# A change to a kernel

A Trainium2 kernel in Tile for eight cores. Each change is traced through the code before it is run; then its result is given, and at the end why.

## The inputs

From the reference program:

~~~python
kernel_name = 'mk_conv_seq_d2_conv_nchw256_6929dd'
~~~

The reference program's inputs, by name, type and shape, before any split over the cores:

~~~text
x: bfloat16 [4, 256, 64, 64]
L0_conv_Wq: bfloat16 [64, 256]
L0_conv_bq: bfloat16 [64]
L0_conv_Wk: bfloat16 [64, 256]
L0_conv_bk: bfloat16 [64]
L0_conv_Wv: bfloat16 [64, 256]
L0_conv_bv: bfloat16 [64]
L0_conv_Wo: bfloat16 [256, 64]
L0_conv_bo: bfloat16 [256]
L0_conv_gamma: bfloat16 [1]
L1_conv_Wq: bfloat16 [32, 256]
L1_conv_bq: bfloat16 [32]
L1_conv_Wk: bfloat16 [32, 256]
L1_conv_bk: bfloat16 [32]
L1_conv_Wv: bfloat16 [256, 256]
L1_conv_bv: bfloat16 [256]
L1_conv_gamma: bfloat16 [1]
~~~

## The kernel

This version passes the check below.

~~~python
import concourse.bass as bass
import concourse.tile as tile
from concourse import mybir
from concourse.libnrt import PhysicalAddress, get_dma_mask_from_physical, logical_to_physical_core_id
_DT = mybir.dt
_AF = mybir.ActivationFunctionType
_ALU = mybir.AluOpType
_AX = mybir.AxisListType
_GROUPS = [10, 9, 7, 4, 2]
_CH = [4, 4, 4, 3, 1]
_NCH = len(_CH)
def input_shard_spec():
    return {"x": (("core_a", "core_b"), None, None, None)}
def _phys(arm, rank):
    base = arm.logical - arm.logical % 8
    return logical_to_physical_core_id(base + rank, arm.node_id_4, trn_type="TRN2")
def _mask(arm, rank):
    return get_dma_mask_from_physical(arm.pa.phys, _phys(arm, rank))
def kernel(tc, ins, outs):
    nc = tc.nc
    bf, f16, f32 = _DT.bfloat16, _DT.float16, _DT.float32
    POOL, SP = mybir.EngineType.Pool, mybir.EngineType.SP
    g = lambda n: ins[n]
    out = outs[0].rearrange("b (t p) h w -> b p t (h w)", p=128)
    PE, ACT, DVE = mybir.EngineType.PE, mybir.EngineType.Activation, mybir.EngineType.DVE
    RO = bass.bass_isa.ReduceOp
    with (
        tc.sbuf_pool(name="const", bufs=1) as cp,
        tc.sbuf_pool(name="ework", bufs=25) as ep,
        tc.sbuf_pool(name="small", bufs=4) as sp,
        tc.sbuf_pool(name="vw", bufs=2) as vp,
    ):
        X = cp.tile([128, 2, 4096], bf, name="X")
        ST = cp.tile([128, 2], f32, name="ST")
        SR = cp.tile([128, 2], f32, name="SR")
        XT = [cp.tile([128, 512], f16, name=f"XT{i}") for i in range(2)]
        RX = [cp.tile([128, 512], f16, name=f"RX{i}") for i in range(2)]
        ORX = [cp.tile([128, 7, 2, 128 * n], bf, name=f"ORX{i}") for i, n in enumerate(_CH)]
        OUT = [cp.tile([128, 2, 128 * n], bf, name=f"OUT{i}") for i, n in enumerate(_CH)]
        NR = cp.tile([128, 64], f32, name="NR")
        SS = cp.tile([128, 64], f32, name="SS")
        Wt = cp.tile([128, 64], f32, name="Wt")
        ACC = cp.tile([128, 1024], f32, name="ACC")
        QV = cp.tile([128, 8192], f16, name="QV", tag="QV")
        Q0 = QV[:, 0:4096]
        V0 = QV[:, 4096:8192].bitcast(f32).rearrange("p (t c) -> p t c", c=64)
        K0 = cp.tile([128, 2, 512], f16, name="K0")
        WqT = cp.tile([128, 2, 128], bf, name="WqT")
        WkT = cp.tile([128, 2, 64], bf, name="WkT")
        WvT = cp.tile([128, 2, 64], bf, name="WvT")
        WvT1 = cp.tile([128, 2, 256], bf, name="WvT1")
        Wq1T = cp.tile([128, 2, 128], bf, name="Wq1T")
        Wk1T = cp.tile([128, 2, 64], bf, name="Wk1T")
        WoT = cp.tile([128, 256], f16, name="WoT")
        GH = cp.tile([128, 448], f16, name="GH")
        GL = cp.tile([128, 192], f16, name="GL")
        GF = cp.tile([64, 192], f32, name="GF")
        B1 = cp.tile([128, 4], f32, name="B1")
        Q1 = cp.tile([128, 2048], f16, name="Q1")
        K1 = cp.tile([128, 2048], f16, name="K1")
        V1 = cp.tile([128, 32, 258], bf, name="V1")
        with (
            tc.collective(
                replica_groups=[list(range(8))],
                shared_outs=[SR[:], RX[0][:], RX[1][:], *[o[:] for o in ORX]], sems=3 + _NCH,
            ) as cc,
            tc.psum_pool(name="psum", bufs=1, reuse_waits="tile") as pp,
            tc.manual_schedule(engines={PE, ACT, DVE, SP}),
        ):
            def ps(dtype=f32, n=1024):
                return pp.tile([128, n], dtype, name="ps", tag="ps", bufs=3)
            def acc_tile(i):
                return pp.tile([128, 512], f32, name=f"acc{i}", tag=f"acc{i}", bufs=1)
            h = nc.sync.partition_id() % 2
            xv = g("x")[0].rearrange("(t p) h w -> p t (h w)", p=128)
            W = cp.tile([128, 256], bf, name="Wqk")
            SA = cp.tile([128, 1], bf, name="SA")
            col = lambda n: g(n)[:].rearrange("(p o) -> p o", o=1)
            nc.scalar.dma_start(out=W[0:64, :], in_=g("L0_conv_Wq")[:, :])
            nc.scalar.dma_start(out=W[64:128, :], in_=g("L0_conv_Wk")[:, :])
            nc.scalar.dma_start(out=SA[64:128, :], in_=col("L0_conv_bk"))
            nc.scalar.dma_start(out=SA[0:64, :], in_=col("L0_conv_bq"))
            warm = sp.tile([128, 1], f32, name="warm")
            nc.vector.memset(warm[:], 0.0)
            nc.scalar.activation(warm[:], warm[:], _AF.Exp)
            for half in range(2):
                off = h * 2048 if half == 0 else (1 - h) * 2048
                for c in range(2):
                    for ct in range(2):
                        nc.sync.dma_start(
                            out=X[:, ct, half * 2048 + c * 1024 : half * 2048 + (c + 1) * 1024],
                            in_=xv[:, ct, bass.ds(off + c * 1024, 1024)],
                        )
            Wv = cp.tile([64, 256], bf, name="Wv")
            nc.sync.dma_start(out=Wv[:], in_=g("L0_conv_Wv")[:, :])
            SB = cp.tile([128, 8], bf, name="SB")
            SF0 = cp.tile([128, 2], f32, name="SF0")
            SF = cp.tile([128, 8], f32, name="SF")
            ident = cp.tile([128, 128], bf, name="ident")
            nc.gpsimd.memset(ident[:], 0.0)
            nc.gpsimd.affine_select(
                out=ident[:], in_=ident[:], compare_op=_ALU.not_equal, fill=1.0, base=0,
                pattern=[[-1, 128]], channel_multiplier=1,
            )
            BV = cp.tile([128, 64], bf, name="BV")
            nc.gpsimd.dma_start(out=BV[:], in_=g("L0_conv_bv")[:].partition_broadcast(128))
            nc.vector.memset(SB[:], 0.0)
            for r in (0, 64):
                nc.vector.memset(SB[r + 32 : r + 34, 1:2], 1.0)
                nc.vector.memset(SB[r + 32 : r + 33, 1:2], 256.0)
                nc.gpsimd.dma_start(out=SB[r : r + 32, 0:1], in_=col("L1_conv_bq"))
                nc.gpsimd.dma_start(out=SB[r : r + 32, 1:2], in_=col("L1_conv_bk"))
            nc.gpsimd.dma_start(out=SB[:, 2:4], in_=g("L0_conv_bo")[:].rearrange("(t p) -> p t", p=128))
            nc.gpsimd.dma_start(out=SB[:, 4:6], in_=g("L1_conv_bv")[:].rearrange("(t p) -> p t", p=128))
            nc.gpsimd.dma_start(out=SB[:, 6:7], in_=g("L0_conv_gamma")[:].partition_broadcast(128))
            nc.gpsimd.dma_start(out=SB[:, 7:8], in_=g("L1_conv_gamma")[:].partition_broadcast(128))
            Wo = cp.tile([128, 2, 64], bf, name="Wo")
            nc.sync.dma_start(out=Wo[:], in_=g("L0_conv_Wo")[:, :].rearrange("(t p) c -> p t c", p=128))
            W1 = cp.tile([64, 256], bf, name="W1")
            nc.sync.dma_start(out=W1[0:32, :], in_=g("L1_conv_Wq")[:, :])
            nc.sync.dma_start(out=W1[32:64, :], in_=g("L1_conv_Wk")[:, :])
            Wv1 = cp.tile([128, 2, 256], bf, name="Wv1")
            nc.sync.dma_start(out=Wv1[:], in_=g("L1_conv_Wv")[:, :].rearrange("(t p) c -> p t c", p=128))
            g0, g1 = SF[:, 6:7], SF[:, 7:8]
            for ct in range(2):
                p = ps(bf, 256)
                nc.tensor.transpose(p[:, 0:128], W[:, ct * 128 : (ct + 1) * 128], ident[:])
                nc.vector.tensor_copy(WkT[:, ct, :], p[:, 64:128])
                nc.scalar.copy(WqT[:, ct, 0:64], p[:, 0:64])
                nc.scalar.copy(WqT[:, ct, 64:128], p[:, 0:64])
            turn = [0]
            def scratch(dtype=f32):
                turn[0] ^= 1
                s = acc_tile(turn[0])[:]
                return s if dtype == f32 else s.bitcast(dtype)
            def kproj(ch):
                p = scratch()
                for ct in range(2):
                    for s in range(2):
                        nc.tensor.matmul(
                            p[64 * s : 64 * s + 64, :], WkT[:, ct, :],
                            X[:, ct, ch * 1024 + s * 512 : ch * 1024 + s * 512 + 512],
                            start=ct == 0, stop=ct == 1,
                        )
                yield
                if ch == 0:
                    b = ps(n=2)
                    for o in range(2):
                        for r in (0, 64):
                            nc.tensor.matmul(b[r : r + 64, o : o + 1], ident[:, 64 * o : 64 * o + 64], SA[:], start=True, stop=True)
                    nc.vector.tensor_copy(SF0[:], b[:])
                nc.vector.tensor_scalar(K0[:, ch, :], p, SF0[:, 1:2], None, op0=_ALU.add)
            def qproj(c):
                p = scratch()
                for ct in range(2):
                    nc.tensor.matmul(p, WqT[:, ct, :], X[:, ct, c * 512 : (c + 1) * 512], start=ct == 0, stop=ct == 1)
                yield
                nc.scalar.activation(Q0[:, c * 512 : (c + 1) * 512], p, _AF.Identity, bias=SF0[:, 0:1])
            def wvt():
                p = scratch(bf)
                for ct in range(2):
                    nc.tensor.transpose(p[:, ct * 64 : ct * 64 + 64], Wv[:, ct * 128 : (ct + 1) * 128], ident[0:64, 0:64])
                yield
                nc.scalar.copy(WvT[:].rearrange("p a b -> p (a b)"), p[:, 0:128])
            def vproj(t0):
                p = scratch()
                for k in range(8):
                    for ct in range(2):
                        nc.tensor.matmul(
                            p[:, k * 64 : k * 64 + 64], X[:, ct, (t0 + k) * 128 : (t0 + k + 1) * 128], WvT[:, ct, :],
                            start=ct == 0, stop=ct == 1,
                        )
                yield
                nc.vector.tensor_tensor(
                    V0[:, t0 : t0 + 8, :], p.rearrange("p (k c) -> p k c", k=8),
                    BV[:].unsqueeze(1).to_broadcast([128, 8, 64]), op=_ALU.add,
                )
            def prep0():
                nc.vector.memset(Wq1T[:], 0.0)
                nc.vector.memset(Wk1T[:], 0.0)
                nc.vector.memset(V1[:, :, 256:257], 1.0)
                nc.vector.tensor_copy(SF[:], SB[:])
            def prep_a(ct):
                p = scratch(bf)
                nc.tensor.transpose(p[:, 0:64], W1[:, ct * 128 : (ct + 1) * 128], ident[0:64, 0:64])
                for et in range(2):
                    nc.tensor.transpose(p[:, 128 + et * 128 : 256 + et * 128], Wv1[:, et, ct * 128 : (ct + 1) * 128], ident[:])
                nc.tensor.transpose(p[0:64, 512:640], Wo[:, ct, :], ident[:])
                yield
                for r in (0, 64):
                    nc.scalar.copy(Wq1T[:, ct, r : r + 32], p[:, 0:32])
                nc.scalar.copy(Wk1T[:, ct, 0:32], p[:, 32:64])
                nc.scalar.copy(WvT1[:, ct, :], p[:, 128:384])
                nc.scalar.activation(WoT[0:64, ct * 128 : (ct + 1) * 128], p[0:64, 512:640], _AF.Identity, scale=g0[0:64])
                if ct == 1:
                    nc.sync.dma_start(out=WoT[64:128, :], in_=WoT[0:64, :])
            def prep_b():
                p = scratch()
                for ct in range(2):
                    nc.tensor.matmul(p[0:64, 0:128], Wo[:, ct, :], Wq1T[:, ct, :], start=ct == 0, stop=ct == 1)
                for ct in range(2):
                    nc.tensor.matmul(p[0:64, 128:192], Wo[:, ct, :], Wk1T[:, ct, :], start=ct == 0, stop=ct == 1)
                for ct in range(2):
                    nc.tensor.matmul(p[0:64, 192:448], Wo[:, ct, :], WvT1[:, ct, :], start=ct == 0, stop=ct == 1)
                yield
                nc.scalar.activation(GF[:], p[0:64, 0:192], _AF.Identity, scale=g0[0:64])
                nc.scalar.activation(GH[0:64, :], p[0:64, 0:448], _AF.Identity, scale=g0[0:64])
                nc.sync.dma_start(out=GH[64:128, :], in_=GH[0:64, :])
            def prep_c():
                p = scratch()
                for ct in range(2):
                    nc.tensor.matmul(p[:, 0:1], Wq1T[:, ct, :], SB[:, 2 + ct : 3 + ct], start=ct == 0, stop=ct == 1)
                for r in range(2):
                    for ct in range(2):
                        nc.tensor.matmul(p[64 * r : 64 * r + 64, 1:2], Wk1T[:, ct, :], SB[:, 2 + ct : 3 + ct], start=ct == 0, stop=ct == 1)
                for et in range(2):
                    for ct in range(2):
                        nc.tensor.matmul(p[:, 2 + et : 3 + et], WvT1[:, ct, et * 128 : et * 128 + 128], SB[:, 2 + ct : 3 + ct], start=ct == 0, stop=ct == 1)
                yield
                nc.vector.tensor_tensor(GL[0:64, :], GF[:], GH[0:64, 0:192], op=_ALU.subtract)
                nc.sync.dma_start(out=GL[64:128, :], in_=GL[0:64, :])
                nc.vector.scalar_tensor_tensor(B1[:, 0:2], p[:, 0:2], g0, SF[:, 0:2], op0=_ALU.mult, op1=_ALU.add)
                nc.vector.scalar_tensor_tensor(B1[:, 2:4], p[:, 2:4], g0, SF[:, 4:6], op0=_ALU.mult, op1=_ALU.add)
                nc.vector.tensor_scalar(B1[:, 2:4], B1[:, 2:4], g1, None, op0=_ALU.mult)
                nc.vector.scalar_tensor_tensor(B1[:, 2:4], SF[:, 2:4], g0, B1[:, 2:4], op0=_ALU.mult, op1=_ALU.add)
            est = {}
            eps = {}
            def energy0(c):
                t, ch = c // 2, c % 2
                p = eps[c] = ps()
                for s in range(2):
                    nc.tensor.matmul(
                        p[:, s * 512 : (s + 1) * 512], Q0[64 * s : 64 * s + 64, t * 128 : (t + 1) * 128],
                        K0[64 * s : 64 * s + 64, ch, :], start=True, stop=True,
                    )
            def softmax0(c):
                e = est[c] = ep.tile([128, 1024], f16, name="E", tag="E")
                p = eps.pop(c)
                nc.vector.tensor_reduce(NR[:, c : c + 1], p[:], op=_ALU.max, axis=_AX.X, negate=True)
                nc.scalar.activation(e[:], p[:], _AF.Exp, bias=NR[:, c : c + 1], accum_out=SS[:, c : c + 1])
            state = {}
            class Group:
                def __init__(self, t0, t1, first):
                    self.t0, self.t1, self.first = t0, t1, first
                    self.nb, self.sl = t1 - t0, slice(2 * t0, 2 * t1)
                    self.acc = None
                def s0(self):
                    gm = sp.tile([128, 1], f32, name="gm")
                    nc.vector.tensor_reduce(gm[:], NR[:, self.sl], op=_ALU.min, axis=_AX.X, negate=True)
                    if not self.first:
                        nc.vector.tensor_tensor(gm[:], gm[:], state["M"][:], op=_ALU.max)
                    self.mr = sp.tile([128, 1], f32, name="mr")
                    nc.gpsimd.partition_all_reduce(self.mr[:], gm[:], 128, RO.max)
                def s1(self):
                    self.nm = sp.tile([128, 1], f32, name="nm")
                    nc.vector.tensor_scalar(self.nm[:], self.mr[:], -1.0, None, op0=_ALU.mult)
                    nc.scalar.activation(Wt[:, self.sl], NR[:, self.sl], _AF.Exp, bias=self.nm[:], scale=-1.0)
                    self.vw = vp.tile([128, 10, 2, 64], f16, name="vw")
                    if not self.first:
                        self.al = sp.tile([128, 1], f32, name="al")
                        nc.scalar.activation(self.al[:], state["M"][:], _AF.Exp, bias=self.nm[:])
                def s2(self, a, b):
                    n = b - a
                    nc.vector.tensor_tensor(
                        self.vw[:, a:b, :, :],
                        V0[:, self.t0 + a : self.t0 + b, :].unsqueeze(2).to_broadcast([128, n, 2, 64]),
                        Wt[:, 2 * (self.t0 + a) : 2 * (self.t0 + b)].rearrange("p (t c) -> p t c", c=2)
                        .unsqueeze(3).to_broadcast([128, n, 2, 64]),
                        op=_ALU.mult,
                    )
                def s3(self):
                    gw = sp.tile([128, 20], f32, name="gw")
                    gs = sp.tile([128, 1], f32, name="gs")
                    nc.vector.tensor_tensor(gw[:, 0 : 2 * self.nb], Wt[:, self.sl], SS[:, self.sl], op=_ALU.mult)
                    nc.vector.tensor_reduce(gs[:], gw[:, 0 : 2 * self.nb], op=_ALU.add, axis=_AX.X)
                    if not self.first:
                        S2 = sp.tile([128, 1], f32, name="S2")
                        nc.vector.scalar_tensor_tensor(S2[:], state["S"][:], self.al[:], gs[:], op0=_ALU.mult, op1=_ALU.add)
                        gs = S2
                    state["M"], state["S"] = self.mr, gs
                def av(self, j):
                    if j == 0:
                        self.acc = [acc_tile(0), acc_tile(1)]
                    e, ch = est.pop(2 * self.t0 + j), j % 2
                    for s in range(2):
                        nc.tensor.matmul(
                            self.acc[ch][64 * s : 64 * s + 64, :], self.vw[:, j // 2, ch, :],
                            e[:, s * 512 : (s + 1) * 512], start=j < 2, stop=j >= 2 * self.nb - 2,
                        )
                def s4(self):
                    for ch in range(2):
                        a = ACC[:, ch * 512 : (ch + 1) * 512]
                        if self.first:
                            nc.vector.tensor_copy(a, self.acc[ch][:])
                        else:
                            nc.vector.scalar_tensor_tensor(a, a, self.al[:], self.acc[ch][:], op0=_ALU.mult, op1=_ALU.add)
            todo = {}
            def at(c, f, *a):
                todo.setdefault(c, []).append((f, a))
            def start(f, *a):
                r = f(*a)
                if r is not None:
                    next(r)
                    flying.append(r)
            def finish():
                while flying:
                    for _ in flying.pop(0):
                        pass
            flying = []
            extra = [
                (qproj, 1), (wvt,), (prep0,), (vproj, 0), (prep_a, 0), (qproj, 2), (prep_a, 1), (vproj, 8), (prep_b,),
                (qproj, 3), (prep_c,), (vproj, 16), (qproj, 4), (vproj, 24), (qproj, 5), (qproj, 6), (qproj, 7),
            ]
            for i, e in enumerate(extra):
                at(i + 1, start, *e)
            start(kproj, 0)
            start(qproj, 0)
            finish()
            energy0(0)
            start(kproj, 1)
            finish()
            energy0(1)
            groups = []
            t0 = 0
            for n in _GROUPS:
                groups.append(Group(t0, t0 + n, t0 == 0))
                t0 += n
            ready = {}
            for G in groups[:-1]:
                cl = 2 * G.t1 - 1
                at(cl, G.s0)
                at(cl + 1, G.s1)
                m = (G.nb + 1) // 2
                at(cl + 2, G.s2, 0, m)
                at(cl + 3, G.s2, m, G.nb)
                at(cl + 3, G.s3)
                ready[cl + 3] = G
            avq, done = [], []
            def avs(n):
                for _ in range(n):
                    if not avq or done:
                        return
                    G, j = avq.pop(0)
                    G.av(j)
                    if j == 2 * G.nb - 1:
                        done.append(G)
            for c in range(64):
                if c + 2 < 64:
                    energy0(c + 2)
                softmax0(c)
                finish()
                if done:
                    done.pop().s4()
                avs(2 if c % 2 or c >= 44 else 1)
                for f, a in todo.pop(c, []):
                    f(*a)
                if c in ready:
                    G = ready.pop(c)
                    avq += [(G, j) for j in range(2 * G.nb)]
            L = groups[-1]
            L.s0()
            for c in sorted(todo):
                for f, a in todo[c]:
                    f(*a)
            for c in sorted(ready):
                G = ready[c]
                avq += [(G, j) for j in range(2 * G.nb)]
            while avq or done:
                if done:
                    done.pop().s4()
                avs(8)
            def kx(cs):
                p = ps()
                for i, c in enumerate(cs):
                    for ct in range(2):
                        for hf in range(2):
                            jc = hf * 4 + c
                            nc.tensor.matmul(
                                p[64 * hf : 64 * hf + 64, i * 512 : (i + 1) * 512], Wk1T[:, ct, :],
                                X[:, ct, jc * 512 : (jc + 1) * 512], start=ct == 0, stop=False,
                            )
                return p
            def qx(cs):
                p = ps()
                for i, c in enumerate(cs):
                    for ct in range(2):
                        nc.tensor.matmul(
                            p[:, i * 512 : (i + 1) * 512], Wq1T[:, ct, :], X[:, ct, c * 512 : (c + 1) * 512],
                            start=ct == 0, stop=False,
                        )
                return p
            def att(jc):
                s = jc % 2
                return (XT if jc < 4 else RX)[jc % 4 // 2][64 * s : 64 * s + 64, :], slice(64 * s, 64 * s + 64)
            def ka(p, cs, hf):
                for w, last in ((GH, False), (GL, True)):
                    for i, c in enumerate(cs):
                        a, r = att(hf * 4 + c)
                        nc.tensor.matmul(
                            p[64 * hf : 64 * hf + 64, i * 512 : (i + 1) * 512], w[r, 128:192], a, start=False, stop=last
                        )
            def qa(p, cs):
                for w, last in ((GH, False), (GL, True)):
                    for i, c in enumerate(cs):
                        a, r = att(c)
                        nc.tensor.matmul(p[:, i * 512 : (i + 1) * 512], w[r, 0:128], a, start=False, stop=last)
            def qevac(p, cs):
                nc.scalar.activation(Q1[:, cs[0] * 512 : (cs[-1] + 1) * 512], p[:], _AF.Identity, bias=B1[:, 0:1])
            kp01 = kx((0, 1))
            L.s1()
            L.s2(0, L.nb)
            L.s3()
            nc.gpsimd.partition_all_reduce(ST[:, 1:2], state["S"][:], 128, RO.add)
            nc.vector.tensor_copy(ST[:, 0:1], L.nm[:])
            for j in range(2 * L.nb):
                L.av(j)
            L.s4()
            qp01 = qx((0, 1))
            kp23 = kx((2, 3))
            nmask = {}
            def swap(dst, src, sem):
                for arm in tc.SwitchCoreId([POOL]):
                    rank = arm.logical % 8
                    pa = PhysicalAddress.from_phys(_phys(arm, rank ^ 1), node_id=arm.node_id_4)
                    m = _mask(arm, rank ^ 1)
                    nmask[sem] = bin(m).count("1")
                    cc.remote_dma(
                        dst, src, remote_sem=cc.sems[sem], pid=pa.pnc, routing_id=pa.rid, dma_engine_mask=m
                    )
            def swapped(dst, sem):
                cc.wait_inc(cc.sems[sem], nmask[sem], acquire=[dst])
            swap(SR[:], ST[:], 0)
            swapped(SR[:], 0)
            fo = sp.tile([128, 8], f32, name="fo")
            nc.vector.tensor_tensor(fo[:, 0:1], ST[:, 0:1], SR[:, 0:1], op=_ALU.min)
            nc.scalar.activation(fo[:, 1:2], ST[:, 0:1], _AF.Exp, bias=fo[:, 0:1], scale=-1.0)
            nc.scalar.activation(fo[:, 2:3], SR[:, 0:1], _AF.Exp, bias=fo[:, 0:1], scale=-1.0)
            nc.vector.tensor_tensor(fo[:, 3:4], fo[:, 1:2], ST[:, 1:2], op=_ALU.mult)
            nc.vector.scalar_tensor_tensor(fo[:, 4:5], SR[:, 1:2], fo[:, 2:3], fo[:, 3:4], op0=_ALU.mult, op1=_ALU.add)
            nc.vector.reciprocal(fo[:, 5:6], fo[:, 4:5])
            nc.vector.tensor_tensor(fo[:, 6:7], fo[:, 5:6], fo[:, 1:2], op=_ALU.mult)
            nc.vector.tensor_scalar(XT[0][:], ACC[:, 0:512], fo[:, 6:7], None, op0=_ALU.mult)
            nc.scalar.activation(XT[1][:], ACC[:, 512:1024], _AF.Identity, scale=fo[:, 6:7])
            swap(RX[0][:], XT[0][:], 1)
            swap(RX[1][:], XT[1][:], 2)
            swapped(RX[0][:], 1)
            swapped(RX[1][:], 2)
            def send(c):
                for arm in tc.SwitchCoreId([POOL]):
                    rank = arm.logical % 8
                    if rank:
                        pa = PhysicalAddress.from_phys(_phys(arm, 0), node_id=arm.node_id_4)
                        cc.remote_dma(
                            ORX[c][:, rank - 1, :, :], OUT[c][:], remote_sem=cc.sems[3 + c],
                            pid=pa.pnc, routing_id=pa.rid, dma_engine_mask=_mask(arm, 0),
                        )
            def write(c):
                i0 = 128 * sum(_CH[:c])
                n = 128 * _CH[c]
                for arm in tc.SwitchCoreId([POOL, SP]):
                    rank = arm.logical % 8
                    if rank == 0:
                        for r in range(8):
                            if r == 1:
                                k = sum(
                                    bin(get_dma_mask_from_physical(_phys(arm, q), arm.pa.phys)).count("1")
                                    for q in range(1, 8)
                                )
                                cc.wait_inc(cc.sems[3 + c], k, acquire=[ORX[c][:]])
                            src = OUT[c][:] if r == 0 else ORX[c][:, r - 1, :, :]
                            lo = (r % 2) * 2048 + i0
                            nc.sync.dma_start(out=out[r // 2][:, :, lo : lo + n], in_=src)
            RES = cp.tile([128, 2, 2048], f32, name="RES", tag="QV")
            def res1(c, ct):
                a, r = att(c)
                p = acc_tile(ct)[:]
                nc.tensor.matmul(p, WoT[r, ct * 128 : (ct + 1) * 128], a, start=True, stop=True)
                sl = slice(c * 512, (c + 1) * 512)
                nc.vector.scalar_tensor_tensor(RES[:, ct, sl], p, B1[:, 2 + ct : 3 + ct], X[:, ct, sl], op0=_ALU.add, op1=_ALU.add)
            def vproj1(jc):
                a, r = att(jc)
                p = ps()
                for k in range(4):
                    j = jc * 4 + k
                    for ct in range(2):
                        nc.tensor.matmul(
                            p[:, k * 256 : (k + 1) * 256], X[:, ct, j * 128 : (j + 1) * 128], WvT1[:, ct, :],
                            start=k % 2 == 0 and ct == 0, stop=False,
                        )
                for k in range(4):
                    o = p[:, k * 256 : (k + 1) * 256]
                    nc.tensor.matmul(o, a[:, k * 128 : (k + 1) * 128], GH[r, 192:448], start=False, stop=k % 2 == 1)
                nc.scalar.activation(
                    V1[:, jc * 4 : jc * 4 + 4, 0:256], p[:].rearrange("p (k c) -> p k c", k=4), _AF.Identity, scale=g1
                )
            mxt = {}
            def rmax(u):
                ib, k = u // 4, u % 4
                if k == 0:
                    mxt[ib] = sp.tile([128, 4], f32, name="mx")
                p = ps()
                for hf in range(2):
                    r = slice(64 * hf, 64 * hf + 64)
                    nc.tensor.matmul(
                        p[:, hf * 512 : (hf + 1) * 512], Q1[r, ib * 128 : (ib + 1) * 128],
                        K1[r, k * 512 : (k + 1) * 512], start=True, stop=True,
                    )
                nc.vector.tensor_reduce(mxt[ib][:, k : k + 1], p[:], op=_ALU.max, axis=_AX.X)
                if k == 3:
                    nm = sp.tile([128, 1], f32, name="nm1")
                    hl = sp.tile([128, 2], f16, name="hl")
                    nc.vector.tensor_reduce(nm[:], mxt[ib][:], op=_ALU.max, axis=_AX.X, negate=True)
                    nc.vector.tensor_scalar(hl[:, 0:1], nm[:], 1.0 / 256, None, op0=_ALU.mult)
                    nc.vector.scalar_tensor_tensor(hl[:, 1:2], hl[:, 0:1], -256.0, nm[:], op0=_ALU.mult, op1=_ALU.add)
                    for r in (32, 96):
                        for q in range(2):
                            nc.sync.dma_start(out=Q1[r + q : r + q + 1, ib * 128 : (ib + 1) * 128], in_=hl[:, q : q + 1])
            ex = {}
            def expo(k):
                ig, jq = k // 4, k % 4
                e = ex[k] = ep.tile([128, 8, 128], bf, name="E1", tag="E")
                p = ps()
                for q in range(4):
                    for hf in range(2):
                        r = slice(64 * hf, 64 * hf + 64)
                        nc.tensor.matmul(
                            p[:, (hf * 4 + q) * 128 : (hf * 4 + q + 1) * 128],
                            K1[r, (4 * jq + q) * 128 : (4 * jq + q + 1) * 128], Q1[r, ig * 128 : (ig + 1) * 128],
                            start=True, stop=True,
                        )
                nc.scalar.activation(e[:].rearrange("p a b -> p (a b)"), p[:], _AF.Exp)
            acc1 = {}
            def av1(k):
                ig, jq = k // 4, k % 4
                e = ex.pop(k)
                if jq == 0:
                    acc1[ig] = acc_tile(ig % 2)
                for b in range(8):
                    nc.tensor.matmul(
                        acc1[ig][:, 0:257], e[:, b, :], V1[:, b // 4 * 16 + 4 * jq + b % 4, 0:257],
                        start=jq == 0 and b == 0, stop=jq == 3 and b == 7,
                    )
            ons = {}
            def norm1(ig):
                rs = sp.tile([128, 1], f32, name="rs")
                on = ons[ig] = sp.tile([128, 256], bf, name="on")
                nc.vector.reciprocal(rs[:], acc1[ig][:, 256:257])
                nc.scalar.activation(on[:], acc1[ig][:, 0:256], _AF.Identity, scale=rs[:])
            def fin1(ig):
                on = ons.pop(ig)
                p = acc1.pop(ig)[:, 320:448].bitcast(bf)
                for ct in range(2):
                    nc.tensor.transpose(p[:, ct * 128 : (ct + 1) * 128], on[:, ct * 128 : (ct + 1) * 128], ident[:])
                c = next(i for i in range(_NCH) if ig < sum(_CH[: i + 1]))
                b = ig - sum(_CH[:c])
                nc.vector.tensor_tensor(
                    OUT[c][:, :, b * 128 : (b + 1) * 128],
                    p.rearrange("p (t n) -> p t n", t=2), RES[:, :, ig * 128 : (ig + 1) * 128], op=_ALU.add,
                )
                return c if ig + 1 == sum(_CH[: c + 1]) else None
            qa(qp01, (0, 1))
            qevac(qp01, (0, 1))
            ka(kp01, (0, 1), 0)
            ka(kp23, (2, 3), 0)
            for c in range(2):
                for ct in range(2):
                    res1(c, ct)
            ka(kp01, (0, 1), 1)
            nc.vector.tensor_scalar(K1[:, 0:1024], kp01[:], B1[:, 1:2], None, op0=_ALU.add)
            qp23 = qx((2, 3))
            ka(kp23, (2, 3), 1)
            nc.scalar.activation(K1[:, 1024:2048], kp23[:], _AF.Identity, bias=B1[:, 1:2])
            qa(qp23, (2, 3))
            qevac(qp23, (2, 3))
            resq = [(c, ct) for c in range(2, 4) for ct in range(2)]
            LEAD = 8
            for u in range(LEAD):
                rmax(u)
                if resq:
                    res1(*resq.pop(0))
                vproj1(u)
            late = []
            for k in range(64 + 2):
                if k < 64:
                    expo(k)
                    if LEAD + k < 64:
                        rmax(LEAD + k)
                if k >= 1 and k - 1 < 64:
                    av1(k - 1)
                    if (k - 1) % 4 == 3:
                        norm1((k - 1) // 4)
                if k >= 2 and (k - 2) % 4 == 3:
                    c = fin1((k - 2) // 4)
                    if c is not None:
                        send(c)
                        late.append((k + 12, c))
                if late and k >= late[0][0]:
                    write(late.pop(0)[1])
            for _, c in late:
                write(c)
~~~

## The check

Each version is built for the chip and then run in the instruction-level simulator with its race detector on. The run must end, and the outputs must be finite and agree with the reference within bounds. A version can fail by a data race, a semaphore race, a deadlock, NaN or inf, wrong values, a read of memory that it has not written, or a refusal by the build. The simulator fills memory that was never written with NaN and refuses most reads of bytes that still belong to an earlier tile. Tile gives a tile its slot at its first write; tiles of one tag take their slots in the order in which the code first writes them, while other ready work may be reordered; a deadlock over slots is found when the kernel is built.

## Change 1, to the kernel above

~~~diff
--- before.py
+++ after.py
@@ -142,12 +142,13 @@
                             X[:, ct, ch * 1024 + s * 512 : ch * 1024 + s * 512 + 512],
                             start=ct == 0, stop=ct == 1,
                         )
-                yield
                 if ch == 0:
                     b = ps(n=2)
                     for o in range(2):
                         for r in (0, 64):
                             nc.tensor.matmul(b[r : r + 64, o : o + 1], ident[:, 64 * o : 64 * o + 64], SA[:], start=True, stop=True)
+                yield
+                if ch == 0:
                     nc.vector.tensor_copy(SF0[:], b[:])
                 nc.vector.tensor_scalar(K0[:, ch, :], p, SF0[:, 1:2], None, op0=_ALU.add)
             def qproj(c):
@@ -155,7 +156,8 @@
                 for ct in range(2):
                     nc.tensor.matmul(p, WqT[:, ct, :], X[:, ct, c * 512 : (c + 1) * 512], start=ct == 0, stop=ct == 1)
                 yield
-                nc.scalar.activation(Q0[:, c * 512 : (c + 1) * 512], p, _AF.Identity, bias=SF0[:, 0:1])
+                for a, b in ((0, 128), (128, 512)) if c == 0 else ((0, 512),):
+                    nc.scalar.activation(Q0[:, c * 512 + a : c * 512 + b], p[:, a:b], _AF.Identity, bias=SF0[:, 0:1])
             def wvt():
                 p = scratch(bf)
                 for ct in range(2):
@@ -287,8 +289,8 @@
                             self.acc[ch][64 * s : 64 * s + 64, :], self.vw[:, j // 2, ch, :],
                             e[:, s * 512 : (s + 1) * 512], start=j < 2, stop=j >= 2 * self.nb - 2,
                         )
-                def s4(self):
-                    for ch in range(2):
+                def s4(self, chs=(0, 1)):
+                    for ch in chs:
                         a = ACC[:, ch * 512 : (ch + 1) * 512]
                         if self.first:
                             nc.vector.tensor_copy(a, self.acc[ch][:])
@@ -306,20 +308,35 @@
                 while flying:
                     for _ in flying.pop(0):
                         pass
+            def vx(jc):
+                p = ps()
+                for k in range(4):
+                    j = jc * 4 + k
+                    for ct in range(2):
+                        nc.tensor.matmul(
+                            p[:, k * 256 : (k + 1) * 256], X[:, ct, j * 128 : (j + 1) * 128], WvT1[:, ct, :],
+                            start=k % 2 == 0 and ct == 0, stop=k % 2 == 1 and ct == 1,
+                        )
+                yield
+                nc.scalar.activation(
+                    V1[:, jc * 4 : jc * 4 + 4, 0:256].bitcast(f16), p[:].rearrange("p (k c) -> p k c", k=4),
+                    _AF.Identity, scale=g1,
+                )
             flying = []
+            EARLY = (2, 3, 6, 7)
             extra = [
                 (qproj, 1), (wvt,), (prep0,), (vproj, 0), (prep_a, 0), (qproj, 2), (prep_a, 1), (vproj, 8), (prep_b,),
                 (qproj, 3), (prep_c,), (vproj, 16), (qproj, 4), (vproj, 24), (qproj, 5), (qproj, 6), (qproj, 7),
             ]
             for i, e in enumerate(extra):
                 at(i + 1, start, *e)
+            at(40, start, vx, 2)
+            at(50, start, vx, 3)
             start(kproj, 0)
             start(qproj, 0)
             finish()
+            start(kproj, 1)
             energy0(0)
-            start(kproj, 1)
-            finish()
-            energy0(1)
             groups = []
             t0 = 0
             for n in _GROUPS:
@@ -345,10 +362,13 @@
                     if j == 2 * G.nb - 1:
                         done.append(G)
             for c in range(64):
-                if c + 2 < 64:
+                if 0 < c < 62:
                     energy0(c + 2)
                 softmax0(c)
                 finish()
+                if c == 0:
+                    energy0(1)
+                    energy0(2)
                 if done:
                     done.pop().s4()
                 avs(2 if c % 2 or c >= 44 else 1)
@@ -365,10 +385,10 @@
             for c in sorted(ready):
                 G = ready[c]
                 avq += [(G, j) for j in range(2 * G.nb)]
-            while avq or done:
-                if done:
-                    done.pop().s4()
-                avs(8)
+            avs(8)
+            G = done.pop()
+            assert not avq
+            G.s4((0,))
             def kx(cs):
                 p = ps()
                 for i, c in enumerate(cs):
@@ -408,13 +428,17 @@
                 nc.scalar.activation(Q1[:, cs[0] * 512 : (cs[-1] + 1) * 512], p[:], _AF.Identity, bias=B1[:, 0:1])
             kp01 = kx((0, 1))
             L.s1()
-            L.s2(0, L.nb)
+            G.s4((1,))
             L.s3()
             nc.gpsimd.partition_all_reduce(ST[:, 1:2], state["S"][:], 128, RO.add)
             nc.vector.tensor_copy(ST[:, 0:1], L.nm[:])
+            L.s2(0, L.nb)
             for j in range(2 * L.nb):
                 L.av(j)
             L.s4()
+            for jc in (6, 7):
+                start(vx, jc)
+                finish()
             qp01 = qx((0, 1))
             kp23 = kx((2, 3))
             nmask = {}
@@ -473,26 +497,30 @@
             RES = cp.tile([128, 2, 2048], f32, name="RES", tag="QV")
             def res1(c, ct):
                 a, r = att(c)
-                p = acc_tile(ct)[:]
+                p = (acc_tile(ct) if c == 0 else ps(n=512))[:]
                 nc.tensor.matmul(p, WoT[r, ct * 128 : (ct + 1) * 128], a, start=True, stop=True)
                 sl = slice(c * 512, (c + 1) * 512)
                 nc.vector.scalar_tensor_tensor(RES[:, ct, sl], p, B1[:, 2 + ct : 3 + ct], X[:, ct, sl], op0=_ALU.add, op1=_ALU.add)
             def vproj1(jc):
                 a, r = att(jc)
                 p = ps()
-                for k in range(4):
-                    j = jc * 4 + k
-                    for ct in range(2):
-                        nc.tensor.matmul(
-                            p[:, k * 256 : (k + 1) * 256], X[:, ct, j * 128 : (j + 1) * 128], WvT1[:, ct, :],
-                            start=k % 2 == 0 and ct == 0, stop=False,
-                        )
+                early = jc in EARLY
+                if not early:
+                    for k in range(4):
+                        j = jc * 4 + k
+                        for ct in range(2):
+                            nc.tensor.matmul(
+                                p[:, k * 256 : (k + 1) * 256], X[:, ct, j * 128 : (j + 1) * 128], WvT1[:, ct, :],
+                                start=k % 2 == 0 and ct == 0, stop=False,
+                            )
                 for k in range(4):
                     o = p[:, k * 256 : (k + 1) * 256]
-                    nc.tensor.matmul(o, a[:, k * 128 : (k + 1) * 128], GH[r, 192:448], start=False, stop=k % 2 == 1)
-                nc.scalar.activation(
-                    V1[:, jc * 4 : jc * 4 + 4, 0:256], p[:].rearrange("p (k c) -> p k c", k=4), _AF.Identity, scale=g1
-                )
+                    nc.tensor.matmul(o, a[:, k * 128 : (k + 1) * 128], GH[r, 192:448], start=early and k % 2 == 0, stop=k % 2 == 1)
+                v, pv = V1[:, jc * 4 : jc * 4 + 4, 0:256], p[:].rearrange("p (k c) -> p k c", k=4)
+                if early:
+                    nc.vector.scalar_tensor_tensor(v, pv, g1, v.bitcast(f16), op0=_ALU.mult, op1=_ALU.add)
+                else:
+                    nc.scalar.activation(v, pv, _AF.Identity, scale=g1)
             mxt = {}
             def rmax(u):
                 ib, k = u // 4, u % 4
@@ -558,33 +586,40 @@
                     p.rearrange("p (t n) -> p t n", t=2), RES[:, :, ig * 128 : (ig + 1) * 128], op=_ALU.add,
                 )
                 return c if ig + 1 == sum(_CH[: c + 1]) else None
+            def kevac(p, cs):
+                nc.scalar.activation(K1[:, cs[0] * 512 : (cs[-1] + 1) * 512], p[:], _AF.Identity, bias=B1[:, 1:2])
             qa(qp01, (0, 1))
             qevac(qp01, (0, 1))
             ka(kp01, (0, 1), 0)
             ka(kp23, (2, 3), 0)
-            for c in range(2):
-                for ct in range(2):
-                    res1(c, ct)
+            resq = [(c, ct) for c in range(4) for ct in range(2)]
+            for _ in range(2):
+                res1(*resq.pop(0))
             ka(kp01, (0, 1), 1)
-            nc.vector.tensor_scalar(K1[:, 0:1024], kp01[:], B1[:, 1:2], None, op0=_ALU.add)
-            qp23 = qx((2, 3))
+            kevac(kp01, (0, 1))
+            rmax(0)
             ka(kp23, (2, 3), 1)
-            nc.scalar.activation(K1[:, 1024:2048], kp23[:], _AF.Identity, bias=B1[:, 1:2])
-            qa(qp23, (2, 3))
-            qevac(qp23, (2, 3))
-            resq = [(c, ct) for c in range(2, 4) for ct in range(2)]
+            kevac(kp23, (2, 3))
+            rmax(1)
             LEAD = 8
-            for u in range(LEAD):
+            vq = [0, 4, 2, 6, 1, 5, 3, 7]
+            for u in range(2, LEAD):
                 rmax(u)
-                if resq:
-                    res1(*resq.pop(0))
-                vproj1(u)
+                if u == 4:
+                    qp23 = qx((2, 3))
+                    qa(qp23, (2, 3))
+                    qevac(qp23, (2, 3))
+                vproj1(vq.pop(0))
+            for jc in vq:
+                vproj1(jc)
             late = []
             for k in range(64 + 2):
                 if k < 64:
                     expo(k)
                     if LEAD + k < 64:
                         rmax(LEAD + k)
+                    if resq and k % 4 == 1:
+                        res1(*resq.pop(0))
                 if k >= 1 and k - 1 < 64:
                     av1(k - 1)
                     if (k - 1) % 4 == 3:
~~~

### Trace

1. Hunks in order.
 - kproj: the `b = ps(n=2)` matmuls move before `yield`.
 - qproj: the evacuation splits in two for c == 0.
 - s4: takes a channel list.
 - vx: new, with `ps` tiles and f16 bits written into V1; scheduled at c=40 and c=50.
 - Start-up: energy0(1) moves into iteration 0, and energy0(2) moves behind that iteration's `finish()`.
 - Tail: one `avs(8)`, then s4 in two halves around L.s1; L.s2 moves after L.s3; vx(6) and vx(7) follow L.s4.
 - res1: uses `ps` for c > 0.
 - vproj1: an early branch on DVE.
 - Layer 1 start: kevac on ACT, rmax(0) and rmax(1) moved up, qp23 later, res1 leftovers inside the k loop.

2. Is `b` still evacuated correctly? Before the yield, kproj(0) holds scratch acc1 and one `ps` slot; qproj(0) holds acc0. `finish()` runs kproj first: SF0, then K0[:,0], then Q0. In qproj the ranges (0,128) and (128,512) cover all 512 columns. SF0 is written before both readers. `b` is generator-local and read only for ch == 0. Closed.

3. Are all energies issued once, with inputs present? Before the loop comes energy0(0): Q0 columns 0:128 and K0[:,0], both written. At c=0, softmax0(0), then `finish()` completes kproj(1), which writes K0[:,1]; then energy0(1) and energy0(2) run, the latter with t=1 in Q0 128:256. At c=1, energy0(3); at c=61, energy0(63); c=62 and 63 issue none. The set 0..63 is complete. energy0(8) at c=6 needs qproj(1), started at c=1 and finished at c=2. Closed.

4. Can the extra `ps` tile of vx close a slot cycle? At c=40 energies 41 and 42 are live and vx takes the third slot once softmax0(40) has released its own. At c=41, energy0(43) comes first on PE and must wait for softmax0(41), on DVE and ACT, whose own matmuls are already issued. But softmax0(41) also writes an E tile: 25 buffers, so tile 16 must have been consumed by av on PE before energy0(43).
 G0 (20 tiles) becomes ready at c=22; from c=23 av goes 2, 1, 2, 1..., reaching 20 at c=35. So tiles 0..19 are gone by c=40, and 16 is among them. energy0(44) needs softmax0(42), tile 17: gone too. The vx slot is evacuated by ACT at c=41, right after softmax0(41).
 For c=50: G1 is ready at c=40 and its counts run 2, 3, 5, 7, ..., 17, 18 over c=41..50. softmax0(51) needs tile 26, which is seventh in G1 and consumed at c=44. No cycle.

5. Are vx's inputs ready? WvT1 comes from prep_a at c=5 and c=7, g1 from prep0 at c=3, and X is loaded. Its evacuation is flushed by `finish()` at c=41 and c=51, and for 6 and 7 immediately. The four jc match `EARLY = (2, 3, 6, 7)`: V1 blocks 8..15 and 24..31.

6. PSUM bits in vx and in early vproj1. Two k of 256 fp32 share one 2 KiB bank. In vx, k=0 ct=0 starts and clears the bank's bits; k=0 ct=1 adds; k=1 ct=0 has no start and finds clear bits, so it overwrites; ct=1 adds. The Trainium skill's PSUM page states that first_mm clears the whole bank's bits on the quadrants the matmul writes and a flagless matmul overwrites where they are clear. In the early vproj1, `start=early and k % 2 == 0` gives start at k=0 and 2; k=1 and 3 overwrite their clear columns. Values come out as intended.

7. Is the in-place DVE line legal and right? `scalar_tensor_tensor(v, pv, g1, v.bitcast(f16), ...)` has one PSUM input, one SBUF input and a [P,1] fp32 scalar; the output is SBUF bf16. That meets the VectorE limit of one PSUM tensor input. f16 and bf16 have equal width, so the view keeps the 258-element row pitch and each element is overwritten only at its own address. Two-port modes, where split order could bite, need a single source in SBUF, which this is not. The result is g1·(GH part) + g1·(Wv X), equal to the old sum. Column 256, the ones, lies outside `0:256`. Closed.

8. The tail: does `avs(8)` finish G3? G2's 14 tiles run at c=55..61, and its s4 falls at c=62. G3 (8 tiles) joins at the end of c=62; c=63 consumes 2; `avs(8)` takes the other 6, appends to `done` and stops. `done.pop()` is G3 and the assert holds. No todo key is above 62 (59+3), so nothing else is lost.
 G.s4((1,)) runs after L.s1: it reads G3's own `al`; `al` has 4 buffers and exactly G1, G2, G3 and L write one. L.s3 needs Wt and L.al, both from L.s1. L.av starts after L.s2, and its acc tiles wait for both s4 halves, which precede L.s2 on DVE. No inversion.

9. Slots after L: kp01 holds one, vx(6) and vx(7) the others; qp01 and kp23 follow the ACT evacuations. Then kp01, qp01 and kp23 fill all three. qevac frees qp01 before anything new; res1(0,0) and (0,1) use acc tiles, the last of which L.s4 released. rmax(0) takes a free slot after kevac(kp01); ka(kp23, 1) needs no new one. qp23 at u == 4 comes with kp23 evacuated. No tile is awaited by its own evacuation.

10. K1 and Q1 ranges for the early rmax. rmax(0) and rmax(1) read K1 0:512 and 512:1024, written by kevac(kp01), and Q1 0:128 from qevac(qp01). rmax(2) reads from column 1024, after kevac(kp23). rmax(4..7) uses ib=1, still below column 1024. qevac(qp23) writes Q1 1024:2048 before rmax(32) and before any maximum row is sent there, so it erases no hl row.

11. vq: six pops for u=2..7 give 0, 4, 2, 6, 1, 5; the remaining 3 and 7 run in the following loop, so V1 is complete before av1.

12. res1 leftovers: six entries at k=1, 5, 9, 13, 17, 21. Chunk 1 is complete at k=5 and first read by fin1(4) at k=21; chunk 2 at k=13 against fin1(8) at k=37; chunk 3 at k=21 against fin1(12) at k=53. RES reuses QV's slot only after the last V0 reader, L.s2, which precedes res1. In the loop expo, rmax and res1 each take a `ps` tile evacuated by ACT or DVE with no dependence on later PE work. Closed.

13. Weighing: no fault was found. The riskiest new access is the f16 view of V1 read and overwritten by one DVE instruction; it is closed by `v.bitcast(f16)` sharing v's exact addresses and width. Next is the fourth `ps` demand at c=40, closed by the av count of 20 at c=35. The remaining doubt is a builder rule on that in-place view. The forecast is a pass.

Verdict before the run: it passes the check (chance of passing: 87 in 100).

### Result

The version passed the check.

## Why change 1 passed

A near version deadlocked:

~~~text
concourse.bass_interp.DeadlockException: Deadlock detected!
Tile acc0_2945 (needed by I-2946, InstMatmult from kernel.py::501) is waiting for a slot of tag 'acc0' (without tag= or offset=, a tile's tag is its name) of pool 'psum' (bufs=1); all of that tag's slots are held by acc0_2835.
If the tiles on a line above must be live at the same time, raise bufs= for their tag or give some of them another tag.
Core 0, ins I-2947, InstTensorScalarPtr from kernel.py::503 deadlocked waiting for instruction I-2946, InstMatmult from kernel.py::501 to complete in instruction I-2947
[cut]
~~~

From that version to this one:

~~~diff
--- before.py
+++ after.py
@@ -498,5 +498,5 @@
             def res1(c, ct):
                 a, r = att(c)
-                p = acc_tile(ct)[:]
+                p = (acc_tile(ct) if c == 0 else ps(n=512))[:]
                 nc.tensor.matmul(p, WoT[r, ct * 128 : (ct + 1) * 128], a, start=True, stop=True)
                 sl = slice(c * 512, (c + 1) * 512)
@@ -619,5 +619,5 @@
                     if LEAD + k < 64:
                         rmax(LEAD + k)
-                    if resq and k % 2:
+                    if resq and k % 4 == 1:
                         res1(*resq.pop(0))
                 if k >= 1 and k - 1 < 64:
~~~

Why it holds: the easiest place to break was the slot order of `acc0` and `acc1` in the layer 1 loop. In this version `resq` still holds six entries there, popped at k=1, 5, 9, 13, 17, 21, all with c > 0, so `(acc_tile(ct) if c == 0 else ps(n=512))[:]` gives them `ps` tiles. Among the res1 calls only c == 0 takes the acc tags, before the loop, once `L.s4` has freed them.

The near version took `acc_tile(ct)` always and popped at odd k. Traced: at k=5, `res1(2, 0)` wants `acc0`, which `av1(0)` took at k=1 for ig=0 and which only `fin1(0)` releases. That call comes later in the same k=5, and its transposes stand behind the blocked matmul on PE, whose order `tc.manual_schedule` fixes. The message fits: the `acc0` slot held by acc0_2835 (likely that ig=0 tile), I-2946 waiting, I-2947 behind it.

The rule comes from code and message: `bufs=1`, and a tile must not be first written before its slot's holder has had its last use on the same in-order queue. By trace, `k % 4 == 1` alone would also fall before each new ig of that parity, after its predecessor's `fin1`. Neither edit alone was run.

On a chip. No chip run of this version is shown, and a pass in the simulator leaves that open.

The trace in hindsight. Step 12 decided it: the six late res1 calls take `ps` tiles whose evacuation needs no later PE work. It did not say that acc tiles would have met `av1` and `fin1`, which is the contrast the near version exposes. The recounted figures hold: 20 G0 tiles by c=35, G1 seventh at c=44, G3 as 2 plus 6, pops at 1 to 21. One sentence of step 4 overstates a wait: at c=42 only energies 42 and 43 hold `ps` slots once vx is evacuated at c=41, so energy0(44) takes the slot that vx left and does not need softmax0(42); the step's conclusion stands. The pass settles step 13's doubt about the builder accepting the in-place `v.bitcast(f16)` view, in build and simulator only. No step rested on left-out lines.

To carry over. When work moves into a loop with a fixed PE order, check for each `bufs=1` tag it takes whether a live tile of that tag has its last use later on the same queue, in that trip or a later one.
